# A change to a kernel

A Trainium2 kernel in Tile for eight cores. Each change is traced through the code before it is run; then its result is given, and at the end why.

## The reference

~~~python
import numpy as np
import jax
import jax.numpy as jnp
def _softmax(x, axis=-1):
    return jax.nn.softmax(x, axis=axis)
def _gelu(x):
    return jax.nn.gelu(x, approximate=True)
def _silu(x):
    return jax.nn.silu(x)
def _sigmoid(x):
    return jax.nn.sigmoid(x)
def _layernorm(x, axis=-1, eps=1e-05):
    m = jnp.mean(x, axis=axis, keepdims=True)
    v = jnp.var(x, axis=axis, keepdims=True)
    return (x - m) / jnp.sqrt(v + eps)
def _scatter_add(tgt, idx, src, axis=0):
    return tgt.at[idx].add(src)
def _segment_sum(src, seg, n):
    return jax.ops.segment_sum(src, seg, n)
kernel_name = 'mk_xattn_ffn_d1_seqx_r8_fc8fdf'
def setup_float32(seed: int=0):
    np.random.seed(seed)
    _w = jnp.asarray
    def _rec_inputs():
        import jax
        import jax.numpy as jnp
        _rk = jax.random.key(0)
        x = 7.22e-05 + 1 * jax.random.normal(jax.random.fold_in(_rk, 1), (16, 64, 256), jnp.float32)
        _lenS = 64 - jax.random.randint(jax.random.fold_in(_rk, 7), (16,), 0, max(1, 64 // 4) + 1, jnp.int32)
        _lenS2 = 64 - jax.random.randint(jax.random.fold_in(_rk, 8), (16,), 0, max(1, 64 // 4) + 1, jnp.int32)
        _ctx_2048P = jax.random.normal(jax.random.fold_in(_rk, 11), (16, 16, 256), jnp.float32)
        _ctx_2048c = jax.random.dirichlet(jax.random.fold_in(_rk, 511), 0.3 * jnp.ones((16,), jnp.float32), (16, 64))
        _ctx_2048t = jnp.einsum('bsk,bkd->bsd', _ctx_2048c, _ctx_2048P)
        _ctx_2048t = _ctx_2048t * jax.lax.rsqrt(jnp.mean(jnp.square(_ctx_2048t)) + 1e-12) * 0.953939
        ctx_2048 = 4.13588e-05 + 0.999923 * (_ctx_2048t + 0.3 * jax.random.normal(jax.random.fold_in(_rk, 611), (16, 64, 256), jnp.float32))
        return (x, ctx_2048)
    x, ctx_2048 = _rec_inputs()
    def _L0_xattn_setup():
        import jax, jax.numpy as jnp
        import numpy as np
        N, E, T, H = (8, 64, 256, 8)
        key = jax.random.key(0)
        ks = jax.random.split(key, 6)
        s = 1.0 / np.sqrt(E)
        return {'mask': jax.random.normal(ks[0], (N, E, T), jnp.float32), 'encodings': jax.random.normal(ks[1], (N, E, T), jnp.float32), 'w_in': jax.random.normal(ks[2], (3 * E, E), jnp.float32) * s, 'b_in': jnp.zeros((3 * E,), jnp.float32), 'w_out': jax.random.normal(ks[3], (E, E), jnp.float32) * s, 'b_out': jnp.zeros((E,), jnp.float32), 'w_ct': jax.random.normal(ks[4], (E, E), jnp.float32) * s, 'b_ct': jnp.zeros((E,), jnp.float32), 'local_size': 64}
    _L0_xattn_all = _L0_xattn_setup()
    _L0_xattn_in = {k: v for k, v in _L0_xattn_all.items() if k in ('w_in', 'b_in', 'w_out', 'b_out', 'w_ct', 'b_ct')}
    del _L0_xattn_all
    def _L0_ffn_setup():
        import jax, jax.numpy as jnp
        import numpy as np
        B, S, DIM = (2, 256, 256)
        INTER = 128
        E = 8
        K = 2
        N_SHARED = 1
        ROUTE_SCALE = 1.0
        key = jax.random.key(0)
        ks = jax.random.split(key, 8)
        s_in = 1.0 / np.sqrt(DIM)
        s_hid = 1.0 / np.sqrt(INTER)
        return {'x': jax.random.normal(ks[0], (B, S, DIM), dtype=jnp.float32), 'gate_w': jax.random.normal(ks[1], (E, DIM), dtype=jnp.float32) * s_in, 'w1': jax.random.normal(ks[2], (E, INTER, DIM), dtype=jnp.float32) * s_in, 'w2': jax.random.normal(ks[3], (E, DIM, INTER), dtype=jnp.float32) * s_hid, 'w3': jax.random.normal(ks[4], (E, INTER, DIM), dtype=jnp.float32) * s_in, 'ws1': jax.random.normal(ks[5], (N_SHARED * INTER, DIM), dtype=jnp.float32) * s_in, 'ws2': jax.random.normal(ks[6], (DIM, N_SHARED * INTER), dtype=jnp.float32) * s_hid, 'ws3': jax.random.normal(ks[7], (N_SHARED * INTER, DIM), dtype=jnp.float32) * s_in}
    _L0_ffn_all = _L0_ffn_setup()
    _L0_ffn_in = {k: v for k, v in _L0_ffn_all.items() if k in ('gate_w', 'w1', 'w2', 'w3', 'ws1', 'ws2', 'ws3')}
    del _L0_ffn_all
    return {'x': x, 'ctx_2048': ctx_2048, 'L0_xattn_w_in': _L0_xattn_in['w_in'], 'L0_xattn_b_in': _L0_xattn_in['b_in'], 'L0_xattn_w_out': _L0_xattn_in['w_out'], 'L0_xattn_b_out': _L0_xattn_in['b_out'], 'L0_xattn_w_ct': _L0_xattn_in['w_ct'], 'L0_xattn_b_ct': _L0_xattn_in['b_ct'], 'L0_ffn_gate_w': _L0_ffn_in['gate_w'], 'L0_ffn_w1': _L0_ffn_in['w1'], 'L0_ffn_w2': _L0_ffn_in['w2'], 'L0_ffn_w3': _L0_ffn_in['w3'], 'L0_ffn_ws1': _L0_ffn_in['ws1'], 'L0_ffn_ws2': _L0_ffn_in['ws2'], 'L0_ffn_ws3': _L0_ffn_in['ws3']}
def reference_float32(x, ctx_2048, L0_xattn_w_in, L0_xattn_b_in, L0_xattn_w_out, L0_xattn_b_out, L0_xattn_w_ct, L0_xattn_b_ct, L0_ffn_gate_w, L0_ffn_w1, L0_ffn_w2, L0_ffn_w3, L0_ffn_ws1, L0_ffn_ws2, L0_ffn_ws3):
    import jax
    import jax.numpy as jnp
    def _L0_xattn_ref(mask, encodings, w_in, b_in, w_out, b_out, w_ct, b_ct, local_size):
        import jax, jax.numpy as jnp
        import numpy as np
        N, E, T, H = (8, 64, 256, 8)
        n, e, t = mask.shape
        d = e // H
        x = jnp.transpose(mask, (0, 2, 1))
        qkv = x @ w_in.T + b_in
        q, k, v = jnp.split(qkv, 3, axis=-1)
        q = q.reshape(n, t, H, d)
        k = k.reshape(n, t, H, d)
        v = v.reshape(n, t, H, d)
        scores = jnp.einsum('bqhd,bkhd->bhqk', q, k) / jnp.sqrt(jnp.asarray(d, q.dtype))
        idx = jnp.arange(t)
        band = jnp.abs(idx[:, None] - idx[None, :]) <= local_size
        neg = jnp.asarray(jnp.finfo(scores.dtype).min, scores.dtype)
        scores = jnp.where(band[None, None], scores, neg)
        attn = jax.nn.softmax(scores, axis=-1)
        o = jnp.einsum('bhqk,bkhd->bqhd', attn, v).reshape(n, t, e)
        o = o @ w_out.T + b_out
        o = jnp.transpose(o, (0, 2, 1))
        y = jax.nn.relu(o) * encodings
        out = jnp.einsum('nit,io->not', y, w_ct) + b_ct[None, :, None]
        return out
    def _L0_ffn_ref(x, gate_w, w1, w2, w3, ws1, ws2, ws3):
        import jax, jax.numpy as jnp
        import numpy as np
        B, S, DIM = (2, 256, 256)
        INTER = 128
        E = 8
        K = 2
        N_SHARED = 1
        ROUTE_SCALE = 1.0
        shape = x.shape
        xf = x.reshape(-1, DIM)
        scores = jax.nn.softmax(xf @ gate_w.T, axis=-1)
        weights, idx = jax.lax.top_k(scores, K)
        weights = weights * ROUTE_SCALE
        h = jnp.einsum('td,eid->eti', xf, w1)
        g = jax.nn.silu(h) * jnp.einsum('td,eid->eti', xf, w3)
        eo = jnp.einsum('eti,edi->etd', g, w2)
        comb = jnp.einsum('tke,tk->te', jax.nn.one_hot(idx, E, dtype=xf.dtype), weights)
        y = jnp.einsum('etd,te->td', eo, comb)
        z = jax.nn.silu(xf @ ws1.T) * (xf @ ws3.T) @ ws2.T
        return (y + z).reshape(shape)
    x = x + _L0_xattn_ref(_layernorm(x, axis=-1), ctx_2048, L0_xattn_w_in, L0_xattn_b_in, L0_xattn_w_out, L0_xattn_b_out, L0_xattn_w_ct, L0_xattn_b_ct, 64)
    x = x + _L0_ffn_ref(_layernorm(x, axis=-1), L0_ffn_gate_w, L0_ffn_w1, L0_ffn_w2, L0_ffn_w3, L0_ffn_ws1, L0_ffn_ws2, L0_ffn_ws3)
    return x
_drawn_inputs = setup_float32
def setup_float32(seed=0):
    import zlib
    import numpy as np
    out = dict(_drawn_inputs(seed))
    spreads = {'L0_xattn_b_in': (0.0, 0.1), 'L0_xattn_b_out': (0.0, 0.1), 'L0_xattn_b_ct': (0.0, 0.1)}
    factors = {}
    for name, (base, spread) in spreads.items():
        noise = np.random.default_rng([zlib.crc32(name.encode()), seed]).standard_normal(out[name].shape)
        drawn = base * np.exp(spread * noise) if base else spread * noise
        out[name] = jnp.asarray(drawn.astype(out[name].dtype))
    for name, factor in factors.items():
        out[name] = (out[name] * factor).astype(out[name].dtype)
    return out
def setup_inputs():
    return {k: jnp.asarray(v).astype(jnp.bfloat16) for k, v in setup_float32(0).items()}
def reference(**inputs):
    out = reference_float32(**{k: v.astype(jnp.float32) for k, v in inputs.items()})
    return jax.tree.map(lambda v: v.astype(jnp.bfloat16), out)
~~~

## The kernel

This version passes the check below.

~~~python
from concourse import mybir
from concourse.libnrt import PhysicalAddress, get_dma_mask_from_physical, logical_to_physical_core_id
from concourse.masks import make_identity
F32 = mybir.dt.float32
BF16 = mybir.dt.bfloat16
U32 = mybir.dt.uint32
ALU = mybir.AluOpType
ACTF = mybir.ActivationFunctionType
AX = mybir.AxisListType
ET = mybir.EngineType
LIMIT = 64.0 / 8.0**0.5
def input_shard_spec():
    b = (("core_a", "core_b", "hbm"), None, None)
    return {"x": b, "ctx_2048": b}
def kernel(tc, ins, outs):
    nc = tc.nc
    ins = {k: v[tuple(slice(None) for _ in v.shape)] for k, v in ins.items()}
    out = outs[0][:, :, :]
    with (
        tc.sbuf_pool(name="sb", bufs=1) as sb,
        tc.psum_pool(name="ps", bufs=1) as ps,
        tc.manual_schedule(engines={ET.PE, ET.DVE, ET.Activation, ET.Pool, ET.SP}),
    ):
        _body(tc, nc, ins, out, sb, ps)
def _body(tc, nc, ins, out, sb, ps):
    x = ins["x"].rearrange("b e t -> (b e) t")
    ctx = ins["ctx_2048"].rearrange("b e t -> (b e) t")
    w_in, b_in = ins["L0_xattn_w_in"], ins["L0_xattn_b_in"]
    w_out, b_out = ins["L0_xattn_w_out"], ins["L0_xattn_b_out"]
    w_ct, b_ct = ins["L0_xattn_w_ct"], ins["L0_xattn_b_ct"]
    gate_w = ins["L0_ffn_gate_w"]
    w1, w2, w3 = ins["L0_ffn_w1"], ins["L0_ffn_w2"], ins["L0_ffn_w3"]
    ws1, ws2, ws3 = ins["L0_ffn_ws1"], ins["L0_ffn_ws2"], ins["L0_ffn_ws3"]
    V, S, G, T, Y = nc.vector, nc.scalar, nc.gpsimd, nc.tensor, nc.sync
    def st(shape, dt, name):
        return sb.tile(shape, dt, name=name, tag=name)
    def pS(name, dt=F32):
        return ps.tile([128, 2, 512 if dt == F32 else 1024], dt, name=name, tag="S", bufs=3)
    def pO(c, name, dt=F32):
        return ps.tile([128, 512 if dt == F32 else 1024], dt, name=name, tag=f"o{c}", bufs=1)
    x_sb = st([128, 256], BF16, "x_sb")
    wq = st([128, 2, 64], BF16, "wq")
    wv = st([128, 2, 64], BF16, "wv")
    brow = st([128, 2, 2, 64], BF16, "brow")
    bd4s = st([128, 544], BF16, "bd4s")
    bd4 = bd4s[:, 0:512].rearrange("p (j f) -> p j f", j=4)
    def diag(t, u):
        return t[:].rearrange("p (j f) -> p j f", f=136)[:, :, 64 * u : 64 * u + 64].rearrange(
            "p j (h r) -> p j h r", r=32)[:, :, :, 0:8]
    bd = st([128, 5, 128], BF16, "bd")
    bc = st([128, 3, 1], BF16, "bc")
    bv = bc[:, 2, :]
    gw = st([8, 256], BF16, "gw")
    ctx_sb = st([128, 256], BF16, "ctx_sb")
    w1T = st([128, 2, 1152], BF16, "w1T")
    w3T = st([128, 2, 1152], BF16, "w3T")
    w2T = st([128, 1, 2304], BF16, "w2T")
    S.preload_act_table_set("natural_log_exp_and_others")
    Y.dma_start(out=x_sb[:], in_=x)
    Y.dma_start(out=wq[:], in_=w_in[0:128, :].unsqueeze(1).to_broadcast([128, 2, 64]))
    ones = st([128, 256], BF16, "ones")
    V.memset(ones[:], 1.0)
    V.memset(bd4s[:], 0.0)
    V.memset(brow[:], 0.0)
    for d in range(2):
        Y.dma_start(out=bc[64 * d : 64 * d + 64, :, :], in_=b_in.rearrange("(a e o) -> e a o", a=3, o=1))
    ident = st([128, 128], BF16, "ident")
    make_identity(nc, ident[:])
    G.dma_start(out=wv[0:64, :, :], in_=w_in[128:192, :].unsqueeze(1).to_broadcast([64, 2, 64]))
    G.dma_start(out=wv[64:128, :, :], in_=w_out.unsqueeze(1).to_broadcast([64, 2, 64]))
    def brow_dma(a, src):
        Y.dma_start(out=brow[0:1, a, :, :], in_=src.rearrange("(o u e) -> o u e", o=1, u=1).to_broadcast([1, 2, 64]))
    V.memset(bd[:], 0.0)
    eps = st([128, 1], F32, "eps")
    V.memset(eps[:], 1e-5)
    brow_dma(0, b_out)
    Y.dma_start(out=gw[:], in_=gate_w)
    Y.dma_start(out=ctx_sb[:], in_=ctx)
    for d in range(2):
        Y.dma_start(out=bd[64 * d : 64 * d + 64, 4, 64 * d : 64 * d + 64], in_=w_ct)
    brow_dma(1, b_ct)
    Y.dma_start_transpose(out=w1T[:, :, 0:128], in_=ws1)
    Y.dma_start_transpose(out=w3T[:, :, 0:128], in_=ws3)
    Y.dma_start_transpose(out=w1T[:, :, 128:1152], in_=w1.rearrange("e i d -> (e i) d"))
    Y.dma_start_transpose(out=w3T[:, :, 128:1152], in_=w3.rearrange("e i d -> (e i) d"))
    Y.dma_start_transpose(out=w2T[:, :, 0:256], in_=ws2)
    Y.dma_start_transpose(out=w2T[:, :, 256:2304], in_=w2.rearrange("e d i -> (e d) i"))
    mside = st([128, 64], BF16, "mside")
    mmain = st([128, 128], BF16, "mmain")
    vp = st([128, 2, 4, 4, 32], BF16, "vp")
    vs = st([128, 2, 4, 4, 32], BF16, "vs")
    onesp = st([128, 4, 32], BF16, "onesp")
    oness = st([128, 2, 4, 32], BF16, "oness")
    jmask = st([128, 4], F32, "jmask")
    bqm = st([128, 4], F32, "bqm")
    V.tensor_reduce(out=jmask[:], in_=ident[:].rearrange("p (g j d) -> p j g d", g=4, j=4), axis=AX.XY, op=ALU.add)
    G.tensor_tensor(out=bqm[:], in0=jmask[:], in1=bc[:, 0, :].to_broadcast([128, 4]), op=ALU.mult)
    G.affine_select(out=mmain[:], in_=ones[:, 0:128], pattern=[[1, 128]], compare_op=ALU.is_ge,
                    fill=0.0, base=64, channel_multiplier=-1)
    G.affine_select(out=mmain[:], in_=mmain[:], pattern=[[-1, 128]], compare_op=ALU.is_ge,
                    fill=0.0, base=64, channel_multiplier=1)
    G.affine_select(out=mside[0:64, :], in_=ones[0:64, 0:64], pattern=[[1, 64]], compare_op=ALU.is_ge,
                    fill=0.0, base=0, channel_multiplier=-1)
    G.affine_select(out=mside[64:128, :], in_=ones[64:128, 0:64], pattern=[[-1, 64]], compare_op=ALU.is_ge,
                    fill=0.0, base=0, channel_multiplier=1)
    G.memset(vs[:], 0.0)
    parts = [[1, 2], [3, 4], [5, 6], [7]]
    every = [st([128, len(rs_), 256], BF16, f"every{n}") for n, rs_ in enumerate(parts)]
    for ev in every:
        G.memset(ev[:], 0.0)
    iota8 = st([128, 8], F32, "iota8")
    G.iota(iota8[:], pattern=[[1, 8]], base=0, channel_multiplier=0, allow_small_or_imprecise_dtypes=True)
    V.memset(onesp[:], 0.0)
    V.memset(oness[:], 0.0)
    for j in range(4):
        V.memset(onesp[:, j, 8 * j : 8 * j + 8], 1.0)
    for a in range(2):
        V.tensor_copy(out=oness[64 * a : 64 * a + 64, a], in_=onesp[64 * a : 64 * a + 64])
    stats1 = st([128, 6], F32, "stats1")
    mv1 = st([128, 2], F32, "mv1")
    stats2 = st([128, 2, 6], F32, "stats2")
    mv2 = st([128, 2], F32, "mv2")
    def ln_rstd(mv, n):
        lv = st([128, 1], F32, "lv" + n)
        rstd = st([128, 1], F32, "rstd" + n)
        S.activation(out=lv[:], in_=mv[:, 1:2], func=ACTF.Ln, bias=eps[:])
        S.activation(out=rstd[:], in_=lv[:], func=ACTF.Exp, scale=-0.5)
        return rstd
    def ln_apply(src, dst, mv, rstd):
        V.tensor_scalar(out=dst, in0=src, scalar1=mv[:, 0:1], scalar2=rstd[:], op0=ALU.subtract, op1=ALU.mult)
    dup = lambda t: t[:].rearrange("p a e -> p (a e)")
    warm = pS("warm")
    def dummy(o, k, start=True):
        n = o.shape[-1]
        for _ in range(k):
            T.matmul(o, ones[:, 0:128], ones[:, 0:n], start=start, stop=True, skip_group_check=True)
    tp = pO(1, "tp", BF16)
    dummy(warm[:, 0, 0:256], 10)
    tp2 = pO(0, "tp2", BF16)
    T.transpose(tp[:, 0:128], dup(wq), ident[:])
    dummy(warm[:, 0, 0:256], 4)
    V.bn_stats(out=stats1[:], in_=x_sb[:])
    V.bn_aggr(out=mv1[:], in_=stats1[:])
    tq = tp[:, 0:128].rearrange("p (a e) -> p a e", a=2)
    tq2 = tp2[:, 0:128].rearrange("p (a e) -> p a e", a=2)
    rstd1 = ln_rstd(mv1, "1")
    hb = [slice(0, 64), slice(64, 128)]
    for d in range(2):
        V.tensor_copy(out=bd[hb[d], 0:2, hb[d]], in_=tq[hb[d]])
    xn = st([128, 256], BF16, "xn")
    ln_apply(x_sb[:], xn[:], mv1, rstd1)
    for d in range(2):
        V.tensor_copy(out=diag(bd4s, d)[hb[d]], in_=tq[hb[d], 0, :].rearrange("p (h j d) -> p j h d", h=2, j=4))
    b2 = brow[:].rearrange("p a b e -> p a (b e)")
    kq = pO(1, "kq")
    qo = [pS(f"qx{j}")[:, 0, 0:256] for j in range(3)] + [kq[:, 256:512]]
    T.transpose(tp2[:, 0:128], dup(wv), ident[:])
    for d in range(2):
        S.copy(out=bd[hb[d], 2:4, hb[d]], in_=tq2[hb[d]])
    T.matmul(kq[:, 0:256], bd[:, 1, :], xn[:], start=True, stop=True)
    for j in range(3):
        T.matmul(qo[j], bd4[:, j, :], xn[:], start=True, stop=True)
    V.memset(vp[:], 0.0)
    kT = st([128, 256], BF16, "kT")
    qm = st([128, 4, 256], BF16, "qm")
    gwT = st([128, 2, 2, 8], BF16, "gwT")
    V.tensor_copy(out=kT[:], in_=kq[:, 0:256])
    T.matmul(qo[3], bd4[:, 3, :], xn[:], start=True, stop=True)
    def q_act(j):
        S.activation(out=qm[:, j, :], in_=qo[j], func=ACTF.Identity, bias=bqm[:, j : j + 1])
    def q_dve(j):
        V.tensor_scalar_add(out=qm[:, j, :], in0=qo[j], scalar1=bqm[:, j : j + 1])
    q_act(0)
    q_dve(1)
    q_act(2)
    q_dve(3)
    SC = 1.0 / (8.0 ** 0.5)
    lnD = st([128, 256], F32, "lnD")
    rD = st([128, 256], F32, "rD")
    on = st([128, 256], BF16, "on")
    yT = st([128, 256], BF16, "yT")
    x2 = st([128, 256], F32, "x2")
    nb = st([128, 1], F32, "nb")
    bcol = st([128, 1], F32, "bcol")
    bctx = st([128, 256], BF16, "bctx")
    x2p = {}
    def x2_0(c):
        cs = slice(128 * c, 128 * c + 128)
        T.matmul(x2p[c], b2[:, 1, :], ones[:, 0:128], start=True, stop=False, skip_group_check=True)
        T.matmul(x2p[c], ident[:], x_sb[:, cs], start=False, stop=False, skip_group_check=True)
        T.matmul(x2p[c], bd[:, 4, :], bctx[:, cs], start=False, stop=False, skip_group_check=True)
    def x2_1(c):
        cs = slice(128 * c, 128 * c + 128)
        T.matmul(x2p[c], bd[:, 4, :], yT[:, cs], start=False, stop=True, skip_group_check=True)
    babs = st([128, 1], F32, "babs")
    def attention(n):
        od = {}
        started = set()
        def od_of(c):
            if c not in od:
                od[c] = pO(c, f"od{c}{n}")
            return od[c][:, 0:256].rearrange("p (a q) -> p a q", a=2)
        def pv_mm(c, g, dst, lhs, rhs, qs, last):
            first = (c, g) not in started
            started.add((c, g))
            T.matmul(od_of(c)[32 * g : 32 * g + 32, dst, qs], lhs, rhs, start=first, stop=last, skip_group_check=True)
        def s_mm(out, r, j, ks, qs):
            T.matmul(out, kT[r, ks], qm[r, j, qs], start=True, stop=True)
        def s_main(c, jp):
            ss = [pS(f"s{c}{jp}{pr}{n}") for pr in range(2)]
            cs = slice(128 * c, 128 * c + 128)
            for jj in range(2):
                for g in range(4):
                    s_mm(ss[g // 2][:, g % 2, 128 * jj : 128 * jj + 128], slice(32 * g, 32 * g + 32), 2 * jp + jj, cs, cs)
            return ss
        def s_side():
            ss = [pS(f"ss{pr}{n}") for pr in range(2)]
            for j in range(4):
                for g in range(4):
                    r = slice(32 * g, 32 * g + 32)
                    o_ = ss[g // 2][:, g % 2, 64 * j : 64 * j + 64]
                    s_mm(o_[0:64], r, j, slice(128, 192), slice(64, 128))
                    s_mm(o_[64:128], r, j, slice(64, 128), slice(128, 192))
            return ss
        def e(ss, mask, w, nm_):
            pms = []
            for pr in range(2):
                src = ss[pr][:, :, 0:256]
                p0 = st([128, 2, 256], BF16, f"p0{nm_}{pr}")
                pm = st([128, 2, 256], BF16, f"pm{nm_}{pr}")
                S.activation(out=p0[:], in_=src, func=ACTF.Exp, scale=SC)
                V.tensor_tensor(out=pm[:].rearrange("p g (j f) -> p (g j) f", f=w),
                                in0=p0[:].rearrange("p g (j f) -> p (g j) f", f=w),
                                in1=mask[:].unsqueeze(1).to_broadcast([128, 512 // w, w]), op=ALU.mult)
                pms.append(pm)
            return pms
        def v_main(pms, c, jp):
            for jj in range(2):
                j = 2 * jp + jj
                for dst in (1, 0):
                    for g in range(4):
                        pv_mm(c, g, dst, vp[:, c, g, j, :] if dst == 0 else onesp[:, j, :],
                              pms[g // 2][:, g % 2, 128 * jj : 128 * jj + 128], slice(0, 128),
                              j == 3 and dst == 0)
        def v_side(pms, a):
                for j in range(4):
                    for dst in (1, 0):
                        for g in range(4):
                            pv_mm(a, g, dst, vs[:, a, g, j, :] if dst == 0 else oness[:, a, j, :],
                                  pms[g // 2][:, g % 2, 64 * j : 64 * j + 64], slice(64 - 64 * a, 128 - 64 * a),
                                  False)
        def norm_a(c):
            cs = slice(128 * c, 128 * c + 128)
            S.activation(out=lnD[:, cs], in_=od_of(c)[:, 1], func=ACTF.Ln)
            S.activation(out=rD[:, cs], in_=lnD[:, cs], func=ACTF.Exp, scale=-1.0)
        def norm_b(c):
            cs = slice(128 * c, 128 * c + 128)
            V.tensor_tensor(out=on[:, cs], in0=od_of(c)[:, 0], in1=rD[:, cs], op=ALU.mult)
        po = {}
        def proj_a(c):
            cs = slice(128 * c, 128 * c + 128)
            T.matmul(po[c][:, 0, 0:128], bd[:, 3, :], on[:, cs], start=True, stop=True)
        def proj_b(c):
            cs = slice(128 * c, 128 * c + 128)
            V.scalar_tensor_tensor(out=yT[:, cs], in0=po[c][:, 0, 0:128], scalar=nb[:], in1=ctx_sb[:, cs],
                                   op0=ALU.max, op1=ALU.mult)
        def proj_c(c):
            V.bn_stats(out=stats2[:, c, :], in_=x2p[c])
            S.copy(out=x2[:, 128 * c : 128 * c + 128], in_=x2p[c])
        qkmax = st([128, 2], F32, "qkmax")
        pv = pO(0, "pv")
        dummy(pv[:, 384:512], 4)
        s0 = s_main(0, 0)
        V.tensor_reduce(out=qkmax[:, 0:1], in_=kT[:], axis=AX.X, op=ALU.max, apply_absolute_value=True)
        for c in range(2):
            cs = slice(128 * c, 128 * c + 128)
            T.matmul(pv[:, cs], xn[:, cs], bd[:, 2, :], start=True, stop=True)
        T.matmul(pv[:, 256:257], bd[:, 3, :], bv, start=True, stop=False)
        T.matmul(pv[:, 256:257], b2[:, 0, :], ones[:, 0:1], start=False, stop=True)
        qu = pO(1, "qu")
        T.matmul(qu[:, 0:256], bd[:, 0, :], xn[:], start=True, stop=True)
        for c in range(2):
            T.matmul(qu[:, 256 + 8 * c : 264 + 8 * c], gw[:, 128 * c : 128 * c + 128], ident[0:8, 0:8],
                     start=True, stop=True)
        vpf = vp[:].rearrange("p c g j f -> p (c g) (j f)")
        vsrc = pv[:, 0:256].rearrange("p (cg j d) -> p cg j d", cg=8, j=4)
        for j in range(4):
            V.tensor_copy(out=vpf[:, :, 40 * j : 40 * j + 8], in_=vsrc[:, :, j, :])
        V.tensor_scalar_mul(out=nb[:], in0=pv[:, 256:257], scalar1=-1.0)
        G.tensor_copy(out=vs[0:64, 0], in_=vp[0:64, 1])
        G.tensor_copy(out=vs[64:128, 1], in_=vp[64:128, 0])
        G.tensor_scalar(out=bcol[:], in0=nb[:], scalar1=-1.0, scalar2=None, op0=ALU.mult)
        G.tensor_scalar(out=bctx[:], in0=ctx_sb[:], scalar1=bcol[:], scalar2=None, op0=ALU.mult)
        s1 = s_side()
        dummy(qu[:, 384:512], 9)
        p0 = e(s0, mmain, 128, "a")
        p1 = e(s1, mside, 64, "c")
        s2 = s_main(0, 1)
        od_of(0)
        v_main(p0, 0, 0)
        p2 = e(s2, mmain, 128, "b")
        s3 = s_main(1, 0)
        v_side(p1, 0)
        V.tensor_reduce(out=qkmax[:, 1:2], in_=qu[:, 0:256], axis=AX.X, op=ALU.max, apply_absolute_value=True)
        V.tensor_reduce(out=babs[:], in_=bc[:, 0, :], axis=AX.X, op=ALU.max, apply_absolute_value=True)
        gpv = qu[:, 256:272].rearrange("p (c e) -> p c e", c=2)
        V.tensor_copy(out=gwT[:, :, 0, :], in_=gpv)
        V.tensor_scalar_mul(out=gwT[:, :, 1, :], in0=gpv, scalar1=-0.5)
        p3 = e(s3, mmain, 128, "d")
        s4 = s_main(1, 1)
        v_main(p2, 0, 1)
        v_side(p1, 1)
        v_main(p3, 1, 0)
        po[0] = pS(f"po0{n}")
        po[1] = pS(f"po1{n}")
        x2p[0] = po[0][:, 1, 0:128]
        x2_0(0)
        wm = pS("wm")
        p4 = e(s4, mmain, 128, "e")
        norm_a(0)
        norm_b(0)
        v_main(p4, 1, 1)
        proj_a(0)
        norm_a(1)
        proj_b(0)
        x2p[1] = pO(0, "x2p1")[:, 0:128]
        x2_0(1)
        dummy(wm[:, 0, 0:128], 2)
        x2_1(0)
        norm_b(1)
        dummy(wm[:, 0, 0:128], 6)
        proj_a(1)
        proj_b(1)
        proj_c(0)
        dummy(wm[:, 0, 0:128], 6)
        x2_1(1)
        fallback(qkmax)
        proj_c(1)
    def fallback(qkmax):
        prod = st([128, 1], F32, "prod")
        pmax = st([1, 1], F32, "pmax")
        flag = st([1, 1], mybir.dt.int32, "flag")
        G.tensor_tensor(out=babs[:], in0=babs[:], in1=qkmax[:, 1:2], op=ALU.add)
        G.tensor_tensor(out=prod[:], in0=qkmax[:, 0:1], in1=babs[:], op=ALU.mult)
        G.tensor_reduce(out=pmax[:], in_=prod[:], axis=AX.C, op=ALU.max)
        G.tensor_scalar(out=flag[:], in0=pmax[:], scalar1=LIMIT, scalar2=None, op0=ALU.is_gt)
        def tail(ds, o):
            S.activation(out=lnD[:], in_=ds[:], func=ACTF.Ln)
            S.activation(out=rD[:], in_=lnD[:], func=ACTF.Exp, scale=-1.0)
            V.tensor_tensor(out=on[:], in0=o, in1=rD[:], op=ALU.mult)
            pt = pS("ptf")
            T.matmul(pt[:, 0, 0:256], bd[:, 3, :], on[:], start=True, stop=True)
            V.scalar_tensor_tensor(out=yT[:], in0=pt[:, 0, 0:256], scalar=nb[:], in1=ctx_sb[:], op0=ALU.max, op1=ALU.mult)
            main1, ptx = x2p[1], pS("ptx")
            for c in range(2):
                x2p[c] = ptx[:, c, 0:128]
                x2_0(c)
                x2_1(c)
            V.bn_stats(out=stats2[:, 0, :], in_=x2p[0])
            S.copy(out=x2[:, 0:128], in_=x2p[0])
            V.tensor_copy(out=main1, in_=x2p[1])
            x2p[1] = main1
        unsafe = nc.values_load(flag[0:1, 0:1], min_val=0, max_val=1)
        with tc.If(unsafe != 0):
            _row_max_fallback(nc, st, pS, pO, ident, ones, kT, qm, vp, tail)
    attention("")
    xn2 = st([128, 256], BF16, "xn2")
    V.bn_aggr(out=mv2[:], in_=stats2[:])
    rstd2 = ln_rstd(mv2, "2")
    S.preload_act_table_set("silu_and_others")
    wm = pS("wm2")
    xnT = [st([128, 128], BF16, f"xnT{c}") for c in range(2)]
    dummy(wm[:, 0, 0:128], 8)
    xtp = [pO(c, f"xtp{c}", BF16) for c in range(2)]
    for c in range(2):
        cs = slice(128 * c, 128 * c + 128)
        ln_apply(x2[:, cs], xn2[:, cs], mv2, rstd2)
        T.transpose(xtp[c][:, 0:128], xn2[:, cs], ident[:])
    for c in range(2):
        V.tensor_copy(out=xnT[c][:], in_=xtp[c][:, 0:128])
    grp = [[1, 2, 3, 4], [5, 0], [6, 7, 8]]
    gs = [slice(0, 512), slice(512, 768), slice(768, 1152)]
    hs = [pS("h0"), None, pS("h2")]
    def h_mm(gi, a, c):
        w = (w1T, w3T)[a]
        for k, e in enumerate(grp[gi]):
            T.matmul(hs[gi][:, a, 128 * k : 128 * k + 128], w[:, c, e * 128 : (e + 1) * 128], xnT[c][:],
                     start=c == 0 and k == 0 and (gi != 1 or a == 0), stop=c == 1 and k == len(grp[gi]) - 1, skip_group_check=True)
    m8 = st([128, 8], F32, "m8")
    nmh = st([128, 1], F32, "nmh")
    t8 = st([128, 8], F32, "t8")
    den = st([128, 8], F32, "den")
    r8 = st([128, 8], F32, "r8")
    p8 = st([128, 8], F32, "p8")
    sm = st([128, 1], F32, "sm")
    rs = st([128, 1], F32, "rs")
    lr = st([128, 8], F32, "lr")
    cb = st([128, 8], F32, "cb")
    comb = st([128, 9], BF16, "comb")
    ix = st([128, 8], U32, "ix")
    sl = st([128, 9 * 128], BF16, "sl")
    u = st([128, 9 * 128], BF16, "u")
    gT = st([128, 9 * 128], BF16, "gT")
    cbs = st([128, 9 * 128], BF16, "cbs")
    def wid(gi):
        return 128 * len(grp[gi])
    def silu(gi):
        S.activation(out=sl[:, gs[gi]], in_=hs[gi][:, 0, 0 : wid(gi)], func=ACTF.Silu)
    def umul(gi):
        V.tensor_tensor(out=u[:, gs[gi]], in0=sl[:, gs[gi]], in1=hs[gi][:, 1, 0 : wid(gi)], op=ALU.mult)
    h_mm(0, 0, 0)
    pg = [pO(0, "pg0"), pO(1, "pg1")]
    for a in range(2):
        for c in range(2):
            T.matmul(pg[a][:, 0:16], xnT[c][:], gwT[:, c].rearrange("p a e -> p (a e)"), start=(c == 0), stop=(c == 1))
    h_mm(0, 1, 0)
    h_mm(0, 0, 1)
    h_mm(0, 1, 1)
    V.tensor_reduce(out=nmh[:], in_=pg[0][:, 8:16], axis=AX.X, op=ALU.min)
    S.activation(out=t8[:], in_=pg[1][:, 0:8], func=ACTF.Tanh, bias=nmh[:], scale=0.5)
    hs[1] = pO(1, "h1")[:].rearrange("p (a f) -> p a f", a=2)
    for c in range(2):
        for a in range(2):
            h_mm(1, a, c)
    h_mm(2, 0, 0)
    V.max(out=m8[:], in_=pg[0][:, 0:8])
    V.max_index(out=ix[:], in_max=m8[:], in_values=pg[0][:, 0:8])
    V.tensor_scalar(out=lr[:], in0=iota8[:], scalar1=ix[:, 0:1], scalar2=None, op0=ALU.is_equal)
    V.tensor_scalar(out=den[:], in0=t8[:], scalar1=-1.0, scalar2=1.0, op0=ALU.mult, op1=ALU.add)
    V.scalar_tensor_tensor(out=cb[:], in0=iota8[:], scalar=ix[:, 1:2], in1=lr[:], op0=ALU.is_equal, op1=ALU.add)
    V.reciprocal(out=r8[:], in_=den[:])
    V.scalar_tensor_tensor(out=comb[:, 1:9], in0=r8[:], scalar=0.5, in1=cb[:], op0=ALU.subtract, op1=ALU.mult)
    V.tensor_scalar(out=p8[:], in0=r8[:], scalar1=-0.5, scalar2=0.0, op0=ALU.add, op1=ALU.add, accum_out=sm[:])
    silu(0)
    silu(1)
    cS = pS("cS")
    cB = [cS[:, 0], pO(0, "cB1"), cS[:, 1]]
    def cb_mm(gi):
        for k, e in enumerate(grp[gi]):
            T.matmul(cB[gi][:, 128 * k : 128 * k + 128], comb[:, e : e + 1].to_broadcast([128, 128]), ident[:],
                     start=True, stop=True)
    cb_mm(0)
    V.tensor_copy(out=comb[:, 0:1], in_=sm[:])
    cb_mm(1)
    umul(0)
    umul(1)
    S.copy(out=cbs[:, gs[0]], in_=cB[0])
    S.copy(out=cbs[:, gs[1]], in_=cB[1][:, 0:256])
    h_mm(2, 1, 0)
    for a in range(2):
        h_mm(2, a, 1)
    cb_mm(2)
    silu(2)
    V.tensor_tensor(out=gT[:, gs[0]], in0=u[:, gs[0]], in1=cbs[:, gs[0]], op=ALU.mult)
    V.tensor_tensor(out=gT[:, gs[1]], in0=u[:, gs[1]], in1=cbs[:, gs[1]], op=ALU.mult)
    V.reciprocal(out=rs[:], in_=sm[:])
    umul(2)
    S.copy(out=cbs[:, gs[2]], in_=cB[2][:, 0:384])
    V.tensor_tensor(out=gT[:, gs[2]], in0=u[:, gs[2]], in1=cbs[:, gs[2]], op=ALU.mult)
    py = pS("py")
    order = [e for g in grp for e in g]
    for n, k in enumerate([0, 1, 2, 3, 4, 5, 6, 7, 8]):
        e = order[k]
        T.matmul(py[:, 0, 0:256], gT[:, 128 * k : 128 * k + 128], w2T[:, 0, 256 * e : 256 * e + 256],
                 start=(n == 0), stop=(n == 8))
    yo = st([128, 256], BF16, "yo")
    V.scalar_tensor_tensor(out=yo[:], in0=py[:, 0, 0:256], scalar=rs[:], in1=x2[:], op0=ALU.mult, op1=ALU.add)
    ov = out.rearrange("(r b) e t -> (b e) r t", r=8)
    with tc.collective(replica_groups=[list(range(8))], shared_outs=[ev[:] for ev in every], sems=4) as cc:
        for arm in tc.SwitchCoreId([ET.Pool]):
            rank = arm.logical % 8
            phys = [
                logical_to_physical_core_id(arm.logical - rank + r, arm.node_id_4, trn_type="TRN2") for r in range(8)
            ]
            root = PhysicalAddress.from_phys(phys[0])
            masks = [get_dma_mask_from_physical(p, phys[0]) for p in phys]
            if rank:
                (part,) = [n for n, rs_ in enumerate(parts) if rank in rs_]
                cc.remote_dma(every[part][:, parts[part].index(rank), :], yo[:], remote_sem=cc.sems[part],
                              pid=root.pnc, routing_id=arm.pa.rid, dma_engine_mask=masks[rank])
            else:
                cc.wait_entry_barrier(synchronizes=[ev[:] for ev in every])
                for n, rs_ in enumerate(parts):
                    cc.wait_inc(cc.sems[n], sum(bin(masks[r]).count("1") for r in rs_), acquire=[every[n][:]])
    Y.dma_start(out=ov[:, 0], in_=yo[:])
    for n, rs_ in enumerate(parts):
        (Y, Y, S, Y)[n].dma_start(out=ov[:, rs_[0] : rs_[-1] + 1], in_=every[n][:])
def _row_max_fallback(nc, st, pS, pO, ident, ones, kT, qm, vp, tail):
    V, S, G, T = nc.vector, nc.scalar, nc.gpsimd, nc.tensor
    band = st([128, 2, 256], BF16, "band")
    G.memset(band[:], 1.0)
    for c in range(2):
        for sg in (1, -1):
            G.affine_select(out=band[:, c, :], in_=band[:, c, :], pattern=[[-sg, 256]], compare_op=ALU.is_ge,
                            fill=0.0, base=64 + sg * 128 * c, channel_multiplier=sg)
    off = st([128, 2, 256], F32, "off")
    V.tensor_scalar(out=off[:], in0=band[:], scalar1=-1.0, scalar2=1e30, op0=ALU.add, op1=ALU.mult)
    jm = st([128, 4], F32, "jm")
    V.tensor_reduce(out=jm[:], in_=ident[:].rearrange("p (g j d) -> p j g d", g=4, j=4), axis=AX.XY, op=ALU.add)
    km = st([128, 4, 256], BF16, "km")
    for j in range(4):
        V.tensor_scalar_mul(out=km[:, j, :], in0=kT[:], scalar1=jm[:, j : j + 1])
    qa = st([128, 256], BF16, "qa")
    qf = st([128, 256], F32, "qf")
    V.tensor_reduce(out=qf[:], in_=qm[:].rearrange("p j q -> p q j"), axis=AX.X, op=ALU.add)
    V.tensor_copy(out=qa[:], in_=qf[:])
    nmq = st([128, 2, 4, 32], BF16, "nmq")
    V.memset(nmq[:], 0.0)
    t = st([128, 4, 256], F32, "fbt")
    m = st([128, 2, 2], F32, "fbm")
    for jp in range(2):
        for pr in range(2):
            for c in range(2):
                s = pS(f"fb{jp}{pr}{c}")
                for gg in range(2):
                    r = slice(64 * pr + 32 * gg, 64 * pr + 32 * gg + 32)
                    T.matmul(s[:, gg, :], qa[r, 128 * c : 128 * c + 128],
                             km[r, 2 * jp : 2 * jp + 2, :].rearrange("p j k -> p (j k)"), start=True, stop=True)
                V.tensor_tensor(out=t[:], in0=s[:].rearrange("p g (j k) -> p (g j) k", j=2),
                                in1=off[:, c, :].unsqueeze(1).to_broadcast([128, 4, 256]), op=ALU.add)
                V.tensor_reduce(out=m[:].rearrange("p g j -> p (g j)"), in_=t[:], axis=AX.X, op=ALU.max)
                dst = nmq[:, c, 2 * pr : 2 * pr + 2, :].rearrange("p g (j r) -> p g j r", r=8)[:, :, 2 * jp : 2 * jp + 2, :]
                V.tensor_scalar_mul(out=dst[:, :, :, 0], in0=m[:], scalar1=-1.0)
                V.scalar_tensor_tensor(out=dst[:, :, :, 1], in0=m[:], scalar=-1.0, in1=dst[:, :, :, 0],
                                       op0=ALU.mult, op1=ALU.subtract)
    nmp = pS("nmp", BF16)
    for c in range(2):
        T.transpose(nmp[:, 0, 128 * c : 128 * c + 128], nmq[:, c].rearrange("p g r -> p (g r)"), ident[:])
    nm = st([128, 4, 256], BF16, "nm")
    for j in range(4):
        V.tensor_scalar_mul(out=nm[:, j, :], in0=nmp[:, 0, 0:256], scalar1=jm[:, j : j + 1])
    ds = st([128, 256], F32, "fbds")
    V.memset(ds[:], 0.0)
    od = pS("fbod")
    d, o = od[:, 0], od[:, 1, 0:256]
    for jp in range(2):
        for c in range(2):
            for pr in range(2):
                s = pS(f"fs{jp}{c}{pr}")
                for gg in range(2):
                    r = slice(64 * pr + 32 * gg, 64 * pr + 32 * gg + 32)
                    for l, src, first in ((kT[r, 128 * c : 128 * c + 128], qm, True), (ones[r, 0:128], nm, False)):
                        T.matmul(s[:, gg, :], l, src[r, 2 * jp : 2 * jp + 2, :].rearrange("p j k -> p (j k)"),
                                 start=first, stop=not first)
                cl = st([128, 2, 512], F32, "fbc")
                p = st([128, 4, 256], BF16, "fbp")
                V.tensor_scalar_min(out=cl[:], in0=s[:], scalar1=200.0)
                S.activation(out=p[:].rearrange("p a q -> p (a q)"), in_=cl[:].rearrange("p a q -> p (a q)"),
                             func=ACTF.Exp, scale=8.0**-0.5)
                V.tensor_tensor(out=p[:], in0=p[:], in1=band[:, c, :].unsqueeze(1).to_broadcast([128, 4, 256]),
                                op=ALU.mult)
                for gg in range(2):
                    g = 2 * pr + gg
                    gs = slice(32 * g, 32 * g + 32)
                    T.matmul(d[gs, :], ones[:, 0:32], p[:, 2 * gg : 2 * gg + 2, :].rearrange("p a q -> p (a q)"),
                             start=c == 0, stop=c == 1, skip_group_check=True)
                    for jj in range(2):
                        T.matmul(o[gs, :], vp[:, c, g, 2 * jp + jj, :], p[:, 2 * gg + jj, :],
                                 start=jp == 0 and c == 0 and jj == 0, stop=jp == 1 and c == 1 and jj == 1,
                                 skip_group_check=True)
        for jj in range(2):
            V.scalar_tensor_tensor(out=ds[:], in0=d[:, 256 * jj : 256 * jj + 256], scalar=jm[:, 2 * jp + jj : 2 * jp + jj + 1],
                                   in1=ds[:], op0=ALU.mult, op1=ALU.add)
    tail(ds, o)
~~~

## The check

Each version is built for the chip and then run in the instruction-level simulator with its race detector on. The run must end, and the outputs must be finite and agree with the reference within bounds. A version can fail by a data race, a semaphore race, a deadlock, NaN or inf, wrong values, a read of memory that it has not written, or a refusal by the build. The simulator fills memory that was never written with NaN and refuses most reads of bytes that still belong to an earlier tile. Tile gives a tile its slot at its first write; tiles of one tag take their slots in the order in which the code first writes them, while other ready work may be reordered; a deadlock over slots is found when the kernel is built.

## Change 1, to the kernel above

~~~diff
--- before.py
+++ after.py
@@ -104,6 +104,12 @@
     G.affine_select(out=mside[64:128, :], in_=ones[64:128, 0:64], pattern=[[-1, 64]], compare_op=ALU.is_ge,
                     fill=0.0, base=0, channel_multiplier=1)
     G.memset(vs[:], 0.0)
+    mneg = st([128, 2, 128], BF16, "mneg")
+    G.memset(mneg[:], 0.0)
+    G.affine_select(out=mneg[:], in_=mneg[:], pattern=[[0, 2], [1, 128]], compare_op=ALU.is_ge,
+                    fill=-1e30, base=64, channel_multiplier=-1)
+    G.affine_select(out=mneg[:], in_=mneg[:], pattern=[[0, 2], [-1, 128]], compare_op=ALU.is_ge,
+                    fill=-1e30, base=64, channel_multiplier=1)
     parts = [[1, 2], [3, 4], [5, 6], [7]]
     every = [st([128, len(rs_), 256], BF16, f"every{n}") for n, rs_ in enumerate(parts)]
     for ev in every:
@@ -222,13 +228,20 @@
                     s_mm(o_[0:64], r, j, slice(128, 192), slice(64, 128))
                     s_mm(o_[64:128], r, j, slice(64, 128), slice(128, 192))
             return ss
-        def e(ss, mask, w, nm_):
+        def mask_mm(tile):
+            for gg in range(2):
+                T.matmul(tile[:, gg, 0:256], ident[:], mneg[:].rearrange("p j q -> p (j q)"), start=False, stop=True,
+                         skip_group_check=True)
+        def e(ss, mask, w, nm_, added=()):
             pms = []
             for pr in range(2):
                 src = ss[pr][:, :, 0:256]
                 p0 = st([128, 2, 256], BF16, f"p0{nm_}{pr}")
                 pm = st([128, 2, 256], BF16, f"pm{nm_}{pr}")
                 S.activation(out=p0[:], in_=src, func=ACTF.Exp, scale=SC)
+                if pr in added:
+                    pms.append(p0)
+                    continue
                 V.tensor_tensor(out=pm[:].rearrange("p g (j f) -> p (g j) f", f=w),
                                 in0=p0[:].rearrange("p g (j f) -> p (g j) f", f=w),
                                 in1=mask[:].unsqueeze(1).to_broadcast([128, 512 // w, w]), op=ALU.mult)
@@ -303,23 +316,24 @@
         v_side(p1, 0)
         V.tensor_reduce(out=qkmax[:, 1:2], in_=qu[:, 0:256], axis=AX.X, op=ALU.max, apply_absolute_value=True)
         V.tensor_reduce(out=babs[:], in_=bc[:, 0, :], axis=AX.X, op=ALU.max, apply_absolute_value=True)
+        p3 = e(s3, mmain, 128, "d")
+        s4 = s_main(1, 1)
+        mask_mm(s4[1])
+        v_main(p2, 0, 1)
         gpv = qu[:, 256:272].rearrange("p (c e) -> p c e", c=2)
         V.tensor_copy(out=gwT[:, :, 0, :], in_=gpv)
         V.tensor_scalar_mul(out=gwT[:, :, 1, :], in0=gpv, scalar1=-0.5)
-        p3 = e(s3, mmain, 128, "d")
-        s4 = s_main(1, 1)
-        v_main(p2, 0, 1)
         v_side(p1, 1)
         v_main(p3, 1, 0)
         po[0] = pS(f"po0{n}")
         po[1] = pS(f"po1{n}")
         x2p[0] = po[0][:, 1, 0:128]
-        x2_0(0)
         wm = pS("wm")
-        p4 = e(s4, mmain, 128, "e")
+        p4 = e(s4, mmain, 128, "e", (1,))
         norm_a(0)
         norm_b(0)
         v_main(p4, 1, 1)
+        x2_0(0)
         proj_a(0)
         norm_a(1)
         proj_b(0)
~~~

### Trace

1. The diff, hunk by hunk.
- Hunk 1 adds `mneg`, [128, 2, 128] BF16, 512 bytes a partition, filled on Pool by one memset and two in-place `affine_select` calls.
- Hunk 2 adds `mask_mm`, two matmuls with `start=False` over `tile[:, gg, 0:256]`, and gives `e` an `added` argument that returns `p0` without the mask multiply.
- Hunk 3 calls `mask_mm(s4[1])`, moves the two `gwT` writes behind `p3`, `s4` and `v_main(p2, 0, 1)`, passes `(1,)` for `p4`, and moves `x2_0(0)` behind `v_main(p4, 1, 1)`. Tags touched: `S` (3 slots of two banks), `o1`, and PE order.

2. `mneg` itself. Both selects have the conditions of `mmain`: 64 + q - p >= 0 and 64 - q + p >= 0, with a zero step over the two copies. In band it holds 0, elsewhere -1e30, which BF16 can represent. Pool runs these before `every` is cleared, with no input from a later engine, so nothing can stall there. Its reader is `mask_mm`, under the same name, and all 128 x 2 x 128 elements are written by the memset first.

3. Operand legality of `mask_mm`. The stationary operand `ident[:]` is 128x128 BF16, the moving operand is 256 contiguous BF16 columns, and the output is 256 fp32 columns in one bank (gg picks the bank, 1024 bytes of 2048). `ident` times `mneg` sums zeros times -1e30 plus one true term, all finite. Keys lie on partitions and queries on columns in both `s_main` and `mneg`, so the orientation fits. Nothing to refuse here.

4. Question: does `start=False` add to the scores? `s_main(1, 1)` has jp = 1 and runs `for jj in range(2)` outside `for g in range(4)`. `s_mm` uses `start=True, stop=True`. The tile `ss[1]` receives g = 2 in bank 0 and g = 3 in bank 1.
- jj = 0, g = 2: writes bank 0, columns 0:128, all 128 partitions, `start=True`. Bits of bank 0 are cleared, then set for columns 0:128.
- jj = 0, g = 3: the same in bank 1.
- jj = 1, g = 2: writes bank 0, columns 128:256, `start=True`.
- jj = 1, g = 3: the same in bank 1.

5. The effect of the jj = 1 matmul. The Trainium skill (PSUM page) states that a matmul with the first flag clears the written-bits of the whole 2 KiB bank on every 32-partition quadrant it writes, leaving the data, and then sets bits only for the columns it writes. Its output has M = 128 keys, so all four quadrants are cleared. After jj = 1, columns 0:128 of both banks hold correct scores with clear bits; columns 128:256 hold scores with set bits.

6. Then `mask_mm(s4[1])` with gg = 0 and 1, both `start=False`, covers columns 0:256. Columns 128:256 accumulate: score plus mask, as intended. Columns 0:128 have clear bits, so the matmul overwrites: the score is lost and the column holds 0 in band or -1e30 outside. TensorE matmuls complete in program order, so this happens on every schedule. The kernel's own code agrees with this bank-wide rule: `h_mm` sets `start` only at `c == 0 and k == 0`, because a later start would drop other columns' bits.

7. What reaches the output. `p4[1]` is `exp(SC * src)` with no multiply. For jj = 0 (j = 2) and g = 2, 3 it is 1 in band and 0 outside, in place of `exp(SC * s)`. `v_main(p4, 1, 1)` feeds it to both the denominator (`onesp`) and the numerator (`vp`) for those heads, for queries 128:256 against keys 128:256. The side keys still carry true exponentials. Nothing is infinite and the denominators stay positive, so no NaN follows.

8. Size of the error. The 128 partitions are two batch items of 64 channels, so g = 2, 3 with j = 2 are two of the eight heads of the second item, on half its positions. Scores after `SC` have a spread near 1, so uniform weights differ from the softmax by an amount comparable with the head output itself. `w_out` spreads this over all 64 channels, then comes the product with `ctx`, and `x2` shifts before layernorm, top-2 routing and the experts; shifted router scores can change an expert choice. This is far above BF16 rounding in those positions. The printed text gives no numeric bound, so some doubt remains about size.

9. The moved `gwT` writes. They read `qu` (tag `o1`); the next `o1` tile is `od1`, first written by `v_side(p1, 1)`, still after them in the code. On DVE they now follow the `p3` multiplies, which need the exponentials of `s3`; `s3` is already issued on PE before `s4` and `v_side(p1, 1)`. No cycle forms.

10. The moved `x2_0(0)`. `po[0]` is now first written after `v_main(p4, 1, 1)`. First-write order on tag `S` stays `s4[0]`, `s4[1]`, `po0`, `wm`, `po1`. The slots come from tiles whose readers are exponentials that do not depend on `po0`. `x2_0(0)` uses bank 1 of `po0` and `proj_a(0)` bank 0, so their starts do not clear each other, and `x2_1(0)` still follows.

11. The `pm` tile of `p4`'s pr = 1 is declared and never written or read; `v_main` gets `p0` in its place, written by the activation. No uninitialized read results.

12. Weighing: the only fault found is the overwrite in step 6, certain on every schedule, silent and finite. The forecast is wrong values, with the unstated tolerance as the main residual doubt.

Verdict before the run: it gives wrong values (chance of passing: 5 in 100).

### Result

The version gave wrong values.

~~~text
AssertionError: relative error 3.745630e-02 > 2e-2
assert 0.03745629931156359 < 0.02
~~~

## Trying a fix

Steps 4 to 6 found it: the relative error 3.745630e-02 against 2e-2 fits the lost j = 2 scores of g = 2, 3. Each bank needs `start=True` only at `jj == 0`, so `mask_mm` finds every score column's bit set.

~~~diff
--- before.py
+++ after.py
@@ -211,6 +211,6 @@
             started.add((c, g))
             T.matmul(od_of(c)[32 * g : 32 * g + 32, dst, qs], lhs, rhs, start=first, stop=last, skip_group_check=True)
-        def s_mm(out, r, j, ks, qs):
-            T.matmul(out, kT[r, ks], qm[r, j, qs], start=True, stop=True)
+        def s_mm(out, r, j, ks, qs, start=True):
+            T.matmul(out, kT[r, ks], qm[r, j, qs], start=start, stop=True, skip_group_check=not start)
         def s_main(c, jp):
             ss = [pS(f"s{c}{jp}{pr}{n}") for pr in range(2)]
@@ -218,5 +218,6 @@
             for jj in range(2):
                 for g in range(4):
-                    s_mm(ss[g // 2][:, g % 2, 128 * jj : 128 * jj + 128], slice(32 * g, 32 * g + 32), 2 * jp + jj, cs, cs)
+                    s_mm(ss[g // 2][:, g % 2, 128 * jj : 128 * jj + 128], slice(32 * g, 32 * g + 32), 2 * jp + jj, cs, cs,
+                         jj == 0)
             return ss
         def s_side():
~~~

At `jj == 0` the bank's bits are cleared and columns 0:128 set; at `jj == 1` columns 128:256 are clear, so that matmul overwrites and sets them. `mask_mm` then adds everywhere. The other three `s_main` calls keep their values, and `s_side` is unchanged. No tile, slot or order changes. A remaining risk is a second numerical fault behind the first, such as the masked exponential at -1e30, which should come out 0. Chance of passing: 92 in 100.

The patched version passed the check.

The pass confirms the cause, and the patch cures it: the mask now adds over all 256 columns, with no order added. No overlap or part of the change is given up. The new `start` reaches all four `s_main` calls, though only `s4[1]` is accumulated onto. `s_side` keeps its starts and needs none mended. The two moves were tested only with the rest, and the patched version was not run on a chip.

## Why change 1 failed

The PSUM rule, stated by the Trainium skill and measured on trn2, decides it: `start=True` clears the written-bits, not the data, of the whole 2 KiB bank on the quadrants written. Before the change `s_mm` had the same start, but no later matmul accumulated onto the scores, so clear bits did not matter. By the measured rule a chip would give the same wrong numbers without an error (not run).

The trace in hindsight. The forecast was right, and for the real cause; steps 4 to 6 decided it. Recounted, these hold: 512 bytes for `mneg`, 1024 of 2048 bytes per mask output, two of eight heads of the second item, queries 128:256, and the first-write order `po0`, `wm`, `po1`. Step 8 rested on a guess, that scores spread near 1 and the error exceeds the unprinted bound. The result settles the second part: the error is about 1.87 times the bound; the spread itself was not measured. The patched version keeps both the `gwT` move and the `x2_0(0)` move and passes, which agrees with steps 9 and 10. No second fault showed.

To carry over. When a change adds a `start=False` matmul over PSUM columns filled by several earlier matmuls, list every `start=True` in that bank and quadrant in order. Only columns written by the last one or after it will accumulate, and the others are overwritten.
